# A change to a kernel

A Trainium2 kernel in raw Bass. Each change is traced through the code before it is run; then its result is given, and at the end why.

## The inputs

From the reference program:

~~~python
kernel_name = 'mk_sandwich_d1_jaxref_r4_d31c33'
~~~

The reference program's inputs, by name, type and shape:

~~~text
L0_attn_x: float32 [1, 2048, 1024]
L0_attn_Wq: float32 [1024, 1024]
L0_attn_Wkv: float32 [1024, 512]
L0_attn_Wo: float32 [1024, 1024]
L0_attn_bo: float32 [1024]
L0_ffn_gate_Wq: int32 [2752, 512]
L0_ffn_up_Wq: int32 [2752, 512]
L0_ffn_down_Wq: int32 [1024, 1376]
L0_ffn_gate_scale: float32 [2752, 16]
L0_ffn_gate_zero: float32 [2752, 16]
L0_ffn_up_scale: float32 [2752, 16]
L0_ffn_up_zero: float32 [2752, 16]
L0_ffn_down_scale: float32 [1024, 43]
L0_ffn_down_zero: float32 [1024, 43]
~~~

## The kernel

This version passes the check below. Parts that the changes do not touch are left out, as marked.

~~~python
# ... lines 1 to 3 stand in the diff
P = 128
BANK = 512
F32, F16, BF16, I32 = mybir.dt.float32, mybir.dt.float16, mybir.dt.bfloat16, mybir.dt.int32
ALU = mybir.AluOpType
ACT = mybir.ActivationFunctionType
AX = mybir.AxisListType
EPS = 1e-5
HEADS, GROUPS = 32, 8
QGROUP = 64
FIRST = 4
# ... lines 14 to 19 stand in the diff
MS = QS * QS
MASKED = -1.0e30
LEAST = -3.0e38
def build_constants(nc, ident, identb, causal, ones, sem):
# ... lines 24 to 37 left out
class RowNorm:
    def __init__(self, nc, ctx, sem, name, in_scale, out_scale):
        self.nc = nc
        self.keep, self.root_scale = in_scale ** -2, (in_scale / out_scale) ** 2
        sb = lambda n, s: ctx.enter_context(nc.sbuf_tensor(f"{name}_{n}", s, F32))
        self.stats, self.mv = sb("stats", [P, 2, 2, 6]), sb("mv", [P, 2, 2])
        self.var, self.root, self.rstd = sb("var", [P, 2]), sb("root", [P, 2]), sb("rstd", [P, 2])
        self.stats_done, self.stats_seen, self.aggr_done, self.var_done, self.root_done, self.rstd_done = (
            sem(f"{name}_{n}") for n in
            ("stats_done", "stats_seen", "aggr_done", "var_done", "root_done", "rstd_done"))
# ... lines 48 to 75 left out
def project_qk(nc, x, wq, wkv, ident, x_hi, x_lo, w_hi, w_lo, wv_hi, wv_lo, qk_hi, qk_lo, sem):
    T, D = x.shape
    KC = D // P
    QK = qk_hi.shape[0]
    NB, TILES, COLS = T // BANK, BANK // P, QK // P
    VC = wv_hi.shape[2]
    RING = 5
    WBUF = 4
# ... lines 84 to 87 left out
    w_loaded = [sem(f"b_w_loaded{s}") for s in range(WBUF)]
# ... lines 89 to 94 left out
    with ExitStack() as ctx:
        sb = lambda n, s, d=F32: ctx.enter_context(nc.sbuf_tensor("b_" + n, s, d))
        X, XN = sb("x", [P, TILES, D]), sb("xn", [P, TILES, D])
        W = sb("w", [P, WBUF, D + 2 * VC])
# ... lines 99 to 249 left out
def attend(nc, x_hi, x_lo, wv_hi, wv_lo, qk_hi, qk_lo, v_sb, ident, identb, causal, ones, c_hi, c_lo, sem):
    T = qk_hi.shape[1]
    D = c_hi.shape[1] * P
    HD = D // HEADS
    NT, NB, REP = T // P, T // BANK, HEADS // GROUPS
# ... lines 255 to 259 left out
    VC = wv_hi.shape[2]
# ... lines 261 to 281 left out
    assert sorted((t, u) for parts in visits for t, u, _, _ in parts) == [
        (t, u) for t in range(NT) for u in range(t // TPB + 1)]
# ... lines 284 to 292 left out
    sums = []
    for b in range(NB):
        first, last = first_of[b], last_of[b]
# ... lines 296 to 299 left out
    sums.sort(key=lambda e: e[4])
    SUMS = len(sums)
# ... lines 302 to 323 left out
    with ExitStack() as ctx:
        sb = lambda n, s, d=F32: ctx.enter_context(nc.sbuf_tensor("c_" + n, s, d))
        ps = lambda n, s, d=F32: ctx.enter_context(nc.psum_tensor("c_" + n, s, d))
# ... lines 327 to 333 left out
        S1 = ps("s1", [P, REP, BANK])
# ... lines 335 to 341 left out
        def _(sp):
            def load_stack(g):
                buf = g % 2
                krows = slice(D + g * HD, D + (g + 1) * HD)
                for row, (qs, ks) in enumerate(((qk_hi, qk_hi), (qk_lo, qk_hi), (qk_hi, qk_lo))):
                    part = slice(row * HD, (row + 1) * HD)
# ... lines 348 to 352 left out
            def load_heads(g):
                buf = g % 2
# ... lines 355 to 386 left out
        def _(pe):
            def visit(g, v):
                buf, parts = g % 2, visits[v]
# ... lines 390 to 465 left out
            def half_value_tile(i, half):
                if half == 0 and i >= 2:
                    pe.wait_ge(v_done, i - 1)
                KC = x_hi.shape[1]
# ... lines 470 to 525 left out
        def _(act):
# ... lines 527 to 536 left out
            for g in range(GROUPS):
                for s in range(STEPS):
# ... lines 539 to 543 left out
                    for h in range(REP):
                        act.wait_ge(scores_done, REP * (STEPS * g + s) + h + 1)
                        nc.scalar.activation(prob(g, s, 0, w)[:, h, :], S2[:, h % 2, 0:w], ACT.Exp,
                                             scale=exp_scale).then_inc(exp_done, 1)
# ... lines 548 to 622 left out
        def _(pool):
# ... lines 624 to 652 left out
            for g in range(GROUPS):
                for a, c in pairs:
                    b = steps[a][0]
                    if a == first_of[b]:
                        for earlier, of in cut_at.get(b, []):
                            if g + earlier >= 0:
                                cut_context(g + earlier, of)
# ... lines 660 to 666 stand in the diff
    wo_loaded, bo_loaded = [sem(f"d_wo_loaded{k}") for k in range(KC)], sem("d_bo_loaded")
    wo_cut_hi, wo_cut_lo = sem("d_wo_cut_hi"), sem("d_wo_cut_lo")
    x_loaded, x1_stored = [sem(f"d_x_loaded{s}") for s in range(2)], [sem(f"d_x1_stored{s}") for s in range(2)]
    y_product, y_read, y_normed, x1_done = sem("d_y_product"), sem("d_y_read"), sem("d_y_normed"), sem("d_x1_done")
    norm_done, turned, hi_done, lo_done = sem("d_norm_done"), sem("d_turned"), sem("d_hi_done"), sem("d_lo_done")
    with ExitStack() as ctx:
        sb = lambda n, s, d=F32: ctx.enter_context(nc.sbuf_tensor("d_" + n, s, d))
        WO, BO = sb("wo", [P, 2, D]), sb("bo", [P, D])
# ... lines 675 to 680 left out
        raw = [t[:, s, :] for t in (WO, XN, X1, Y) for s in range(2)]
# ... lines 682 to 686 left out
        def _(sp):
# ... lines 688 to 690 left out
            def store_rows(i):
                for s in range(2):
                    sp.wait_ge(x1_done, 2 * i + s + 1)
                    sp.dma_start(x1_dram[tokens(i, s), :], X1[:, s, :]).then_inc(x1_stored[s], 16)
            for k in range(KC):
                sp.dma_start(raw[k], wo[k * P:(k + 1) * P, :]).then_inc(wo_loaded[k], 16)
            sp.dma_start(BO[:], bo.rearrange("(o n) -> o n", o=1).broadcast_to([P, D])).then_inc(bo_loaded, 16)
            load_rows(0)
# ... lines 699 to 704 stand in the diff
        @block.tensor
        def _(pe):
            def product_chunk(i, s, k):
                ch, cl = (c[:, k, tokens(i, s)] for c in (c_hi, c_lo))
                for stat, w, a, z in ((ch, wo_hi, 1, 0), (ch, wo_lo, 0, 0), (cl, wo_hi, 0, 1)):
                    for n in range(0, D, BANK):
# ... lines 711 to 713 left out
            def product(i, s):
# ... lines 715 to 717 left out
                last.then_inc(y_product, 1)
# ... lines 719 to 740 left out
        def _(dve):
            def read_product(i, s):
                dve.wait_ge(y_product, 2 * i + s + 1)
                nc.vector.scalar_tensor_tensor(Y[:, s, :], YP[:, s, :], 1.0 / (CS * WS), BO[:],
                                               ALU.mult, ALU.add).then_inc(y_read, 1)
            def cut_turned(i):
                for s in range(2):
                    dve.wait_ge(hi_done, 2 * i + s + 1)
                    nc.vector.tensor_tensor(x2_lo[:, :, tokens(i, s)], XT[:, s, :].rearrange("p (c t) -> p c t", t=P),
                                            x2_hi[:, :, tokens(i, s)], ALU.subtract).then_inc(lo_done, 1)
            def body(i, first=False, last=False):
                read_product(i, 1)
                y_norm.on_vector(dve, i, lambda s: dve.wait_ge(y_read, 2 * i + s + 1),
                                 lambda s: Y[:, s, :], lambda s: Y[:, s, :], y_normed)
                if not first:
                    cut_turned(i - 1)
# ... lines 757 to 762 stand in the diff
                                 lambda ap: ap.rearrange("p (j r q two) -> p two j q r", two=2, r=RUNS, q=P // RUNS))
            for k in range(KC):
                dve.wait_ge(wo_cut_hi, k + 1)
                nc.vector.scalar_tensor_tensor(wo_lo[:, k, :], raw[k], WS, wo_hi[:, k, :],
                                               ALU.mult, ALU.subtract).then_inc(wo_cut_lo, 1)
            dve.wait_ge(bo_loaded, 16)
            read_product(0, 0)
            body(0, first=True)
# ... lines 771 to 776 stand in the diff
            def cut_turned(i):
                for s in range(2):
                    act.wait_ge(turned, 2 * i + s + 1)
                    nc.scalar.activation(x2_hi[:, :, tokens(i, s)], XT[:, s, :].rearrange("p (c t) -> p c t", t=P),
                                         ACT.Copy).then_inc(hi_done, 1)
            for k in range(KC):
                act.wait_ge(wo_loaded[k], 16)
                nc.scalar.activation(wo_hi[:, k, :], raw[k], ACT.Copy, scale=WS).then_inc(wo_cut_hi, 1)
            y_norm.on_scalar(act, 0)
            x_norm.on_scalar(act, 0)
            with act.Fori(1, PAIRS) as i:
# ... lines 788 to 793 stand in the diff
            def residual(i, first):
                for s in range(2):
                    if not first:
                        pool.wait_ge(x1_stored[s], 16 * i)
                    pool.wait_ge(x_loaded[s], 16 * i + 16)
                    pool.wait_ge(y_normed, 2 * i + s + 1)
                    nc.gpsimd.tensor_tensor(X1[:, s, :], X[:, s, :], Y[:, s, :], ALU.add).then_inc(x1_done, 1)
# ... lines 801 to 807 stand in the diff
    inter = quantised[0][0].shape[1]
    FULL, REST = inter // P, inter % P
    RUN = QGROUP // 2
# ... lines 811 to 817 stand in the diff
    pairs += [(kind, c) for c in range(4, FULL - 1, 2) for kind in ("gate", "up")] + [("both", FULL - 1)]
    PAIRS = len(pairs)
    units = [(q, p) for q in range(PAIRS) for p in range(NB // 2)]
    def role(q):
        return pairs[q][0]
# ... lines 823 to 829 left out
    AT_START = len(tasks)
# ... lines 831 to 834 left out
    for u in units:
        q, p = u
# ... lines 837 to 844 stand in the diff
                put(u, (None, place, DOWN, number))
    assert sum(1 for t in tasks if t[2] == DOWN) == len(downs)
    AHEAD = (PLAIN - 1, 0)
    ahead = beside[PLAIN - 1, 1][0]
    unit_of = {k: u for u, ks in beside.items() for k in ks}
# ... lines 850 to 861 left out
        return {"gate": tiles(q), "up": [], "both": ["11", "12"], "rest": tiles(q)}[role(q)]
    def hs(q):
        return {"gate": [], "up": tiles(q), "both": ["21", "22"], "rest": tiles(q)}[role(q)]
    def joins(q):
        return ["U2", "U3", "22", "U4", "11", "21", "12"] if fast(q) else []
    def weight_cuts(q):
        return ["W1"] if role(q) == "rest" else ["W1", "S", "W2"] if fast(q) else ["W1", "W2"]
# ... lines 869 to 872 left out
    cut_no = {key: n + 1 for n, key in enumerate((q, name) for q in range(PAIRS) for name in weight_cuts(q))}
# ... lines 874 to 900 left out
    def rows_of_words(task):
        _, _, kind, at = task
# ... lines 903 to 917 left out
    def copies(task):
        _, _, kind, at = task
        if kind == DOWN and downs[at][0] >= FULL // 2:
            return sum(1 + 2 * n // RUN for _, n, _ in down_loads(at))
        return 3 if kind is not None else 2 * (1 + 2 * JC)
    def loaded_by(k):
        return 16 * sum(copies(tasks[i]) for i in range(k % 2, k + 1, 2))
# ... lines 925 to 933 stand in the diff
    h_done, hi_done, lo_done = (sem(f"e_{n}") for n in ("h_done", "hi_done", "lo_done"))
    hi_stored, lo_stored = ([sem(f"e_{n}_stored{s}") for s in range(2)] for n in ("hi", "lo"))
    t_part, t_made, t3_part, t3_made, t_cut_hi, t_cut_lo = (
        sem(f"e_{n}") for n in ("t_part", "t_made", "t3_part", "t3_made", "t_cut_hi", "t_cut_lo"))
# ... lines 938 to 950 stand in the diff
        PS = ctx.enter_context(nc.psum_tensor("e_ps", [P, 8, BANK], F32))
        block = ctx.enter_context(nc.Block())
        P1, U2, U3 = (SUMS[:, i, :] for i in range(3))
# ... lines 954 to 960 stand in the diff
            tok = slice((2 * p + block_of) * BANK, (2 * p + block_of + 1) * BANK)
            return x[:, half * JC:(half + 1) * JC, tok]
        def b_of(p, half, block_of):
            return rows_of(x2_hi, p, half, block_of), rows_of(x2_lo, p, half, block_of)
# ... lines 965 to 990 left out
        def _(sp):
            def load(k):
                slot = k % 2
                if k >= 2:
                    sp.wait_ge(scaled, k - 1)
                _, _, kind, at = tasks[k]
                if kind == DOWN:
                    words, scales, zeros = quantised[DOWN]
                    half = downs[at][1]
                    cols = slice(half * BANK, (half + 1) * BANK)
                    for first, n, row in down_loads(at):
                        g = row // RUN
                        sp.dma_start(RAW[first:first + n, slot, :], words[row:row + n, cols]
                                     ).then_inc(raw_loaded[slot], 16)
                        for table, dst in ((zeros, ZEROS), (scales, SCALES)):
                            if downs[at][0] < FULL // 2:
                                sp.dma_start(dst[:, slot, :], table[g:g + P // RUN, cols].unsqueeze(0)
                                             .broadcast_to([RUN, P // RUN, BANK])).then_inc(raw_loaded[slot], 16)
                            else:
                                for r in range(n // RUN):
                                    sp.dma_start(dst[first + r * RUN:first + (r + 1) * RUN, slot, :],
                                                 table[g + r:g + r + 1, cols].broadcast_to([RUN, BANK])
                                                 ).then_inc(raw_loaded[slot], 16)
                elif kind is not None:
                    words, scales, zeros = quantised[kind]
                    sp.dma_start(RAW[:, slot, :].rearrange("p (j i) -> p j i", j=JC),
                                 words.rearrange("(j p) i -> p j i", p=P)[:, :, at * P:(at + 1) * P]
                                 ).then_inc(raw_loaded[slot], 16)
                    for table, dst in ((zeros, ZEROS), (scales, SCALES)):
                        sp.dma_start(dst[:, slot, :], table[:, at * BANK:(at + 1) * BANK].unsqueeze(0)
                                     .broadcast_to([RUN, P // RUN, BANK])).then_inc(raw_loaded[slot], 16)
                else:
                    for of in (GATE, UP):
                        words, scales, zeros = quantised[of]
                        into = slice(of * REST, (of + 1) * REST)
                        sp.dma_start(RAW[:, slot, :].rearrange("p (j i) -> p j i", j=JC)[:, :, into],
                                     words.rearrange("(j p) i -> p j i", p=P)[:, :, at * P:]
                                     ).then_inc(raw_loaded[slot], 16)
                        for j in range(JC):
                            col = at * BANK + j * REST
                            for table, dst in ((zeros, ZEROS), (scales, SCALES)):
                                sp.dma_start(dst[:, slot, j * P + into.start:j * P + into.stop],
                                             table[:, col:col + REST].unsqueeze(0).broadcast_to([RUN, P // RUN, REST])
                                             ).then_inc(raw_loaded[slot], 16)
            def store_down(number):
                m, half = downs[number]
                n, planes = rows_of_words(tasks[down_task[number]])
                c = 2 * m if planes == 2 else FULL - 1 + m - FULL // 2
                cols = slice(half * BANK, (half + 1) * BANK)
                for buf, done, dram, stored in ((DH, down_hi, wd_hi, down_hi_stored), (DL, down_lo, wd_lo, down_lo_stored)):
# ... lines 1041 to 1047 stand in the diff
                    if k + 2 < len(tasks):
                        load(k + 2)
                q, p = u
                if u == units[-1]:
# ... lines 1052 to 1059 left out
                    for i, (w, h) in enumerate(((wd_hi, h_hi), (wd_lo, h_lo))):
                        sp.dma_start(first.weights(i), w[0:FIRST * P, :].rearrange("(c p) d -> p c d", p=P)
                                     ).then_inc(first.loaded, 16)
# ... lines 1063 to 1073 stand in the diff
                    c, half = output(q, name)
                    n = height(q)
                    at = slice((2 * p + half) * BANK, (2 * p + half + 1) * BANK)
                    sp.wait_ge(hi_done, i + 1)
                    sp.dma_start(h_hi[c * P:c * P + n, at], HH[0:n, i % 2, :]).then_inc(hi_stored[i % 2], 16)
                    sp.wait_ge(lo_done, i + 1)
                    sp.dma_start(h_lo[c * P:c * P + n, at], HL[0:n, i % 2, :]).then_inc(lo_stored[i % 2], 16)
        @block.tensor
        def _(pe):
# ... lines 1083 to 1106 left out
            def strassen(u):
# ... lines 1108 to 1111 left out
                for name, weights, slot, rows in steps:
                    bank_free(u, name)
                    if weights:
                        pe.wait_ge(cut_lo, cut_no[q, weights])
# ... lines 1116 to 1120 left out
            for u in units:
                pe.wait_ge(cut_lo, cut_no[u[0], "W1"])
                (strassen if fast(u[0]) else plain)(u)
        @block.vector
        def _(dve):
            def unpack(k):
                slot, (q, i, kind, at) = k % 2, tasks[k]
                n, planes = rows_of_words(tasks[k])
                if k:
                    dve.wait_ge(shifted, k)
                dve.wait_ge(raw_loaded[slot], loaded_by(k))
                for part, plane, odd in unpacks(tasks[k]):
                    if odd:
                        last = nc.vector.tensor_scalar(NIBBLES[part, plane, :], RAW[part, slot, :], 15, None,
                                                       ALU.bitwise_and)
                    else:
                        last = nc.vector.tensor_scalar(NIBBLES[part, plane, :], RAW[part, slot, :], 4, 15,
# ... lines 1138 to 1144 stand in the diff
                dve.wait_ge(unpacked, k + 1)
                nc.vector.tensor_tensor(W[0:n, i, 0:planes, :], NIBBLES[0:n, 0:planes, :],
                                        ZEROS[0:n, slot, :].unsqueeze(1).broadcast_to([n, planes, BANK]),
                                        ALU.subtract).then_inc(shifted, 1)
            def cut_down(number):
# ... lines 1150 to 1154 left out
                nc.vector.scalar_tensor_tensor(DL[0:n, 0:planes, :], W[0:n, i, 0:planes, :], WS, DH[0:n, 0:planes, :],
                                               ALU.mult, ALU.subtract).then_inc(down_lo, 1)
            def cut(q, name):
                dve.wait_ge(cut_hi, cut_no[q, name])
                (lo, of), (hi, _) = cut_of(name, q, w_lo), cut_of(name, q, w_hi)
                nc.vector.scalar_tensor_tensor(lo, of, GS, hi, ALU.mult, ALU.subtract).then_inc(cut_lo, 1)
            def make_t1_t2(p, j):
# ... lines 1162 to 1167 left out
                nc.vector.tensor_tensor(t1, b12, b11, ALU.subtract).then_inc(t_part, 1)
# ... lines 1169 to 1202 left out
            def gated(u, name):
# ... lines 1204 to 1209 left out
                of, signal, value = tile_of(u, name)
                gate, gate_name = silu_of(q, name)
# ... lines 1212 to 1215 left out
                up = of[n:2 * n, :] if role(q) == "rest" else of
                nc.vector.scalar_tensor_tensor(H[0:n, i % 2, :], up, HS * in_scale, SILU[0:n, p, silu_slot(gate_name), :],
                                               ALU.mult, ALU.mult).then_inc(h_done, 1)
            def join(u, name):
                q, p = u
                no = join_no[u + (name,)]
                of, with_, out = {"U2": ("P6", P1, U2), "U3": ("P7", U2, U3), "22": ("P5", U3, None),
                                  "U4": ("P5", U2, U2), "11": ("P2", P1, None), "21": ("P4", U3, None),
                                  "12": ("P3", U2, None)}[name]
                if name == "U2":
                    dve.wait_ge(copied, copy_no[u])
                if no > 1:
                    dve.wait_ge(joined, no - 1)
                key = u + (name,)
                if name in ("U2", "U3") and u == (PLAIN, 0):
                    dve.wait_ge(t_cut_lo, t_no(0, 4, JC - 1))
                if out is None:
                    out = summed_in(u, name)
                    if key in silu_waits and silu_waits[key]:
                        dve.wait_ge(h_done, silu_waits[key])
                    if key in h_no and h_no[key] > 2:
                        dve.wait_ge(lo_done, h_no[key] - 2)
                dve.wait_ge(product, product_no[u + (of,)])
                nc.vector.tensor_tensor(out, bank(u, of), with_, ALU.add).then_inc(joined, 1)
# ... lines 1240 to 1276 left out
            def strassen(u):
# ... lines 1278 to 1306 left out
                for name in cuts[2:] if p else []:
                    cut(q + 1, name)
                join(u, "12")
# ... lines 1310 to 1318 stand in the diff
                    if k != ahead:
                        unpack(k)
                (strassen if fast(u[0]) else plain)(u)
        @block.scalar
        def _(act):
            def cut(q, name):
                hi, of = cut_of(name, q, w_hi)
                if name == "S":
                    act.wait_ge(summed, sums_before(q) + 3)
                elif name == "W2" and fast(q):
                    act.wait_ge(summed, sums_before(q) + 4)
                else:
                    act.wait_ge(scaled, task_no[q, ("W1", "W2").index(name)] + 1)
                nc.scalar.activation(hi, of, ACT.Copy, scale=GS).then_inc(cut_hi, 1)
            def cut_down(number):
                k = down_task[number]
                n, planes = rows_of_words(tasks[k])
                act.wait_ge(scaled, k + 1)
# ... lines 1337 to 1350 left out
            def silu(u, name):
# ... lines 1352 to 1354 left out
                of, signal, value = tile_of(u, name)
# ... lines 1356 to 1361 left out
            def lead(u, name):
                q, _ = u
                if name not in hs(q):
                    return
                n, i = height(q), h_no[u + (name,)] - 1
                if i >= 2:
                    act.wait_ge(hi_stored[i % 2], 16 * (i // 2))
                    act.wait_ge(lo_done, i - 1)
                act.wait_ge(h_done, i + 1)
                nc.scalar.activation(HH[0:n, i % 2, :], H[0:n, i % 2, :], ACT.Copy).then_inc(hi_done, 1)
# ... lines 1372 to 1406 left out
            def strassen(u):
# ... lines 1408 to 1415 left out
                nc.scalar.activation(P1, bank(u, "P1"), ACT.Copy).then_inc(copied, 1)
# ... lines 1417 to 1433 left out
                lead(u, "21")
                if late:
                    cut_t(1, 4, 3)
                silu(u, "12")
# ... lines 1438 to 1444 stand in the diff
        @block.gpsimd
        def _(pool):
            def scale(k):
                n, planes = rows_of_words(tasks[k])
                w = W[0:n, tasks[k][1], 0:planes, :]
                pool.wait_ge(shifted, k + 1)
                nc.gpsimd.tensor_tensor(w, w, SCALES[0:n, k % 2, :].unsqueeze(1).broadcast_to([n, planes, BANK]), ALU.mult
                                        ).then_inc(scaled, 1)
            def sums(q):
                a11, a12, a21, a22 = W[:, 0, 0, :], W[:, 0, 1, :], W[:, 1, 0, :], W[:, 1, 1, :]
                done = sums_before(q)
                pool.wait_ge(scaled, task_no[q, 1] + 1)
# ... lines 1457 to 1460 left out
                if q > PLAIN:
                    pool.wait_ge(cut_lo, cut_no[q - 1, "S"])
                nc.gpsimd.tensor_tensor(S[:, 0, :], a21, a22, ALU.add).then_inc(summed, 1)
                pool.wait_ge(summed, done + 1)
                nc.gpsimd.tensor_tensor(S[:, 1, :], S[:, 0, :], a11, ALU.subtract).then_inc(summed, 1)
                pool.wait_ge(summed, done + 2)
                nc.gpsimd.tensor_tensor(S[:, 2, :], a12, S[:, 1, :], ALU.subtract).then_inc(summed, 1)
                nc.gpsimd.tensor_tensor(a21, a11, a21, ALU.subtract).then_inc(summed, 1)
            def trail(u, name):
                q, _ = u
                n, i = height(q), h_no[u + (name,)] - 1
                if i >= 2:
                    pool.wait_ge(lo_stored[i % 2], 16 * (i // 2))
# ... lines 1474 to 1480 stand in the diff
                for k in beside.get(u, []):
                    if k != ahead:
                        scale(k)
                if p and q + 1 < PAIRS and fast(q + 1):
                    sums(q + 1)
                for name in hs(q):
                    if u == AHEAD and name == hs(q)[-1]:
                        scale(ahead)
# ... lines 1489 to 1494 stand in the diff
    def weights(self, i):
        return self.tiles[i][:, 0:FIRST * 2 * BANK].rearrange("p (c d) -> p c d", c=FIRST)
# ... lines 1497 to 1503 stand in the diff
    CHUNKS = FULL + 1
    BLOCK = 2 * P
    ROUNDS = T // BLOCK // 2
    APART = 16
    parts = [(FIRST, 8), (8, 12), (12, APART), (APART, FULL)]
    w_loaded, part_loaded = ([sem(f"f_{n}_loaded{i}") for i in range(len(parts))] for n in ("w", "part"))
    h_loaded = [sem(f"f_h_loaded{u}") for u in range(2)]
    x_loaded = [sem(f"f_x_loaded{u}") for u in range(2)]
    stored = [sem(f"f_stored{u}") for u in range(2)]
# ... lines 1513 to 1519 stand in the diff
        norm = RowNorm(nc, ctx, sem, "f_norm", HS * WS, 1.0)
        YP = ctx.enter_context(nc.psum_tensor("f_yp", [P, 2, 2, D], F32))
        block = ctx.enter_context(nc.Block())
# ... lines 1523 to 1529 stand in the diff
                for buf, src in ((H_HI, h_hi), (H_LO, h_lo)):
                    sp.dma_start(buf[:, u, 0:FULL, :], src[0:FULL * P, rows(i, u)].rearrange("(c p) t -> p c t", p=P)
                                 ).then_inc(h_loaded[u], 16)
                    sp.dma_start(buf[0:REST, u, FULL, :], src[FULL * P:, rows(i, u)]).then_inc(h_loaded[u], 16)
# ... lines 1534 to 1536 left out
            def store(i, u):
                sp.wait_ge(added, 4 * i + 2 * u + 2)
                sp.dma_start(out[rows(i, u), :].rearrange("(s p) d -> p s d", p=P), Z[:, u]).then_inc(stored[u], 16)
# ... lines 1540 to 1559 left out
            for u in range(2):
                sp.wait_ge(stored[u], 16 * ROUNDS)
        @block.tensor
        def _(pe):
            def part_product(u, s, c, opening):
# ... lines 1565 to 1569 left out
                for stat, w, a, z in ((hh, wh, 1, 0), (hh, wl, 0, 0), (hl, wh, 0, 1)):
                    for n in range(0, D, BANK):
                        last = nc.tensor.matmul(YP[:, u, s, n:n + BANK], stat, w[:, n:n + BANK],
                                                start=(c == 0 and a == 1), stop=(c == CHUNKS - 1 and z == 1))
                return last
            def arrived(c):
                if c == 0:
# ... lines 1577 to 1583 stand in the diff
                    arrived(c)
                    for u in range(2):
                        for s in range(2):
                            part_product(u, s, c, True)
                arrived(APART)
# ... lines 1589 to 1604 left out
        def _(dve):
            def normalise(i, u, first):
                if not first:
                    dve.wait_ge(stored[u], 16 * i)
# ... lines 1609 to 1614 left out
                    normalise(i, u, False)
        @block.scalar
        def _(act):
# ... lines 1618 to 1628 stand in the diff
        def _(pool):
            for signal, value in stored_before:
# ... lines 1631 to 1638 stand in the diff
                for u in range(2):
                    pool.wait_ge(x_loaded[u], 16 * i + 16)
                    for s in range(2):
# ... lines 1642 to 1644 left out
def sandwich_layer(nc, x, wq, wkv, wo, bo, gate_q, up_q, down_q, gate_s, gate_z, up_s, up_z,
                   down_s, down_z, out):
    T, D = x.shape
    NT, KC = T // P, D // P
    VC = wkv.shape[1] // 2
    QK = D + VC
    inter = gate_q.shape[1]
    qk_hi, qk_lo = (nc.dram_tensor(n, (QK, T), F16).ap() for n in ("qk_hi", "qk_lo"))
    h_hi, h_lo = (nc.dram_tensor(n, (inter, T), F16).ap() for n in ("h_hi", "h_lo"))
    wd_hi, wd_lo = (nc.dram_tensor(n, (inter, D), F16).ap() for n in ("wd_hi", "wd_lo"))
    x1_dram = nc.dram_tensor("x1_dram", (T, D), F32).ap()
    with ExitStack() as whole:
        def sem(name):
            return whole.enter_context(nc.semaphore(name))
        def tensor(stack, name, shape, dtype, side="left"):
            return stack.enter_context(nc.sbuf_tensor(name, shape, dtype, side=side))
# ... lines 1661 to 1668 stand in the diff
                with ExitStack() as stage:
                    w_hi, w_lo = (tensor(stage, n, [P, KC, QK], F16) for n in ("w_hi", "w_lo"))
                    project_qk(nc, x, wq, wkv, ident, c_hi, c_lo, w_hi, w_lo, wv_hi, wv_lo, qk_hi, qk_lo, sem)
# ... lines 1672 to 1684 stand in the diff
def by_turns(rows):
    full = rows // P * P
    return [at + r * (P // RUNS) + q for at in range(0, full, P) for q in range(P // RUNS) for r in range(RUNS)] + list(
        range(full, rows))
def even_then_odd(rows):
    words = by_turns(rows // 2)
# ... lines 1691 to 1695 left out
def kernel(**inputs):
# ... lines 1697 to 1701 left out
    shape = np.shape(inputs["L0_attn_x"])
# ... lines 1703 to 1716 left out
        args.append(nc.dram_tensor(name, a.shape, mybir.dt.from_np(a.dtype), kind="ExternalInput").ap())
# ... lines 1718 to 1721 left out
~~~

## The check

Each version is built for the chip and then run in the instruction-level simulator with its race detector on. The run must end, and the outputs must be finite and agree with the reference within bounds. A version can fail by a data race, a semaphore race, a deadlock, NaN or inf, wrong values, a read of memory that it has not written, or a refusal by the build. The simulator fills memory that was never written with NaN and refuses most reads of bytes that still belong to an earlier tile.

## Change 1, to the kernel above

~~~diff
--- before.py
+++ after.py
@@ -1,3 +1,4 @@
+import math
 from contextlib import ExitStack
 import concourse.bass as bass
 from concourse import mybir
@@ -14,6 +15,7 @@
 RUNS = 4
 XS = 16.0
 WS = 1024.0
+GS = WS / 4
 QS = 16.0
 CS = 64.0
 HS = 16.0
@@ -660,7 +662,7 @@
                     add_pair(g, a, c)
             cut_context(GROUPS - 1, NB - 2)
             cut_context(GROUPS - 1, NB - 1)
-def project_context(nc, c_hi, c_lo, wo, bo, x, x1_dram, ident, x2_hi, x2_lo, sem):
+def project_context(nc, c_hi, c_lo, wo, bo, x, x1_dram, ident, x2_hi, x2_lo, opening, sem):
     KC, T = c_hi.shape[1], c_hi.shape[2]
     D = KC * P
     PAIRS = T // P // 2
@@ -699,6 +701,9 @@
             with sp.Fori(0, PAIRS - 1) as i:
                 store_rows(i)
                 load_rows(i + 1)
+            sp.wait_ge(y_product, 2 * PAIRS)
+            for chunk in range(2):
+                opening.load(sp, chunk)
             store_rows(PAIRS - 1)
             for s in range(2):
                 sp.wait_ge(x1_stored[s], 16 * PAIRS)
@@ -757,6 +762,9 @@
                 if not last:
                     dve.wait_ge(x1_done, 2 * i + 1)
                     read_product(i + 1, 0)
+                else:
+                    dve.wait_ge(y_product, 2 * PAIRS)
+                    opening.unpack(dve)
                 x_norm.on_vector(dve, i, lambda s: dve.wait_ge(x1_done, 2 * i + s + 1), lambda s: X1[:, s, :],
                                  lambda s: XN[:, s, :].rearrange("p (two j q r) -> p two j q r", two=2, r=RUNS, q=P // RUNS),
                                  norm_done,
@@ -771,6 +779,7 @@
             with dve.Fori(1, PAIRS - 1) as i:
                 body(i)
             body(PAIRS - 1, last=True)
+            opening.trail(dve)
             cut_turned(PAIRS - 1)
         @block.scalar
         def _(act):
@@ -788,6 +797,7 @@
                 y_norm.on_scalar(act, i)
                 cut_turned(i - 1)
                 x_norm.on_scalar(act, i)
+            opening.lead(act)
             cut_turned(PAIRS - 1)
         @block.gpsimd
         def _(pool):
@@ -801,7 +811,8 @@
             residual(0, True)
             with pool.Fori(1, PAIRS) as i:
                 residual(i, False)
-def gate_and_up(nc, x2_hi, x2_lo, quantised, wd_hi, wd_lo, h_hi, h_lo, first, sem):
+            opening.scale(pool)
+def gate_and_up(nc, x2_hi, x2_lo, quantised, wd_hi, wd_lo, h_hi, h_lo, opening, first, sem):
     KC, T = x2_hi.shape[1], x2_hi.shape[2]
     D = KC * P
     NB = T // BANK
@@ -811,7 +822,6 @@
     JC = D // 2 // P
     assert FULL % 4 == 1 and REST == QGROUP and NB == 4 and D == 2 * BANK and JC == 4
     GATE, UP, DOWN = range(3)
-    GS = WS / 4
     in_scale = 1.0 / (XS * GS)
     PLAIN = 5
     pairs = [("gate", 0), ("up", 0), ("rest", FULL), ("gate", 2), ("up", 2)]
@@ -837,8 +847,8 @@
         if q + 1 < PAIRS and p < len(tasks_of(q + 1)):
             task_no[q + 1, p] = len(tasks)
             put(u, (q + 1, p) + tasks_of(q + 1)[p])
-        places = [1] if p == 0 and q + 1 < PAIRS and q != PLAIN else [0, 1] if q + 1 == PAIRS else []
-        for place in places:
+        for place in {0: [1] if q + 1 < PAIRS and q != PLAIN else [],
+                      1: [0, 1] if role(q + 1) == "rest" else [0] if q < 3 else []}[p] if q + 1 < PAIRS else []:
             number = sum(1 for t in tasks if t[2] == DOWN)
             if number < len(downs):
                 down_in.setdefault(u, []).append(number)
@@ -925,9 +935,8 @@
     made_beside = {(0, 0): [(0, 0)], (0, 1): [(0, 1)], (1, 0): [(0, 2)], (1, 1): [(0, 3)], (2, 0): [], (2, 1): [],
                    (3, 0): [(1, 0), (1, 1)], (3, 1): [(1, 2), (1, 3)]}
     T_MADE = 3 * 2 * JC
-    raw_loaded = [sem(f"e_raw_loaded{s}") for s in range(2)]
-    unpacked, shifted, scaled, summed = (sem(f"e_{n}") for n in ("unpacked", "shifted", "scaled", "summed"))
-    cut_hi, cut_lo = sem("e_cut_hi"), sem("e_cut_lo")
+    raw_loaded, unpacked, shifted, scaled = opening.raw_loaded, opening.unpacked, opening.shifted, opening.scaled
+    cut_hi, cut_lo, summed = opening.cut_hi, opening.cut_lo, sem("e_summed")
     down_hi, down_lo, down_hi_stored, down_lo_stored = (
         sem(f"e_down_{n}") for n in ("hi", "lo", "hi_stored", "lo_stored"))
     product, copied, joined, silu_done = (sem(f"e_{n}") for n in ("product", "copied", "joined", "silu_done"))
@@ -938,13 +947,10 @@
     counter = {"silu": silu_done, "h": h_done, "join": joined, "copy": copied}
     with ExitStack() as ctx:
         sb = lambda n, s, d=F32: ctx.enter_context(nc.sbuf_tensor("e_" + n, s, d))
-        RAW, NIBBLES = sb("raw", [P, 2, BANK], I32), sb("nibbles", [P, 2, BANK], I32)
-        ZEROS, SCALES = sb("zeros", [P, 2, BANK]), sb("scales", [P, 2, BANK])
-        W, S = sb("w", [P, 2, 2, BANK]), sb("s", [P, 3, BANK])
-        w_hi, w_lo = (sb(n, [P, 2, 7, BANK], F16) for n in ("w_hi", "w_lo"))
+        RAW, NIBBLES, ZEROS, SCALES = opening.raw, opening.nibbles, opening.zeros, opening.scales
+        W, S, SUMS, w_hi, w_lo = opening.w, opening.s, opening.sums, opening.w_hi, opening.w_lo
         t_hi, t_lo = (sb(n, [P, 3, JC, BANK], F16) for n in ("t_hi", "t_lo"))
         t0_hi, t0_lo = (first.tiles[i][:].rearrange("p (t j i) -> p t j i", t=3, j=JC) for i in range(2))
-        SUMS = sb("sums", [P, 3, BANK])
         DH, DL = sb("dh", [P, 2, BANK], F16), sb("dl", [P, 2, BANK], F16)
         SILU, H = sb("silu", [P, 2, 4, BANK]), sb("h", [P, 2, BANK])
         HH, HL = sb("hh", [P, 2, BANK], F16), sb("hl", [P, 2, BANK], F16)
@@ -954,7 +960,7 @@
         A11, A12, S3, A22, S1, S2, S4 = range(7)
         def cut_of(name, q, w):
             if name == "S":
-                return w[:, q % 2, S1:S4 + 1, :], S[:]
+                return w[:, q % 2, S1:S4 + 1, :], S
             i = ("W1", "W2").index(name)
             return w[:, q % 2, 2 * i:2 * i + 2, :], W[:, i]
         def rows_of(x, p, half, block_of):
@@ -1041,7 +1047,7 @@
                     sp.wait_ge(done, number + 1)
                     sp.dma_start(dram[c * P:c * P + n * planes, cols].rearrange("(c p) d -> p c d", c=planes),
                                  buf[0:n, 0:planes, :]).then_inc(stored, 16)
-            for k in range(AT_START + 2):
+            for k in range(AT_START, AT_START + 2):
                 load(k)
             for u in units:
                 for k in beside.get(u, []):
@@ -1063,11 +1069,12 @@
                         for of in range(2):
                             sp.dma_start(first.rows(i, of), h[0:FIRST * P, of * 2 * P:(of + 1) * 2 * P]
                                          .rearrange("(c p) t -> p c t", p=P)).then_inc(first.loaded, 16)
-                if role(q) != "up":
+                downs_first = role(q) != "up" or u in made_beside
+                if downs_first:
                     for number in down_in.get(u, []):
                         store_down(number)
                 for name in hs(q):
-                    if role(q) == "up" and name == hs(q)[2]:
+                    if not downs_first and name == hs(q)[2]:
                         for number in down_in.get(u, []):
                             store_down(number)
                     i = h_no[u + (name,)] - 1
@@ -1138,7 +1145,9 @@
                                                        ALU.logical_shift_right, ALU.bitwise_and)
                 last.then_inc(unpacked, 1)
                 if k >= AT_START:
-                    dve.wait_ge(cut_lo, cut_no[unit_of[k][0], weight_cuts(unit_of[k][0])[-1]])
+                    of, beside_p = unit_of[k]
+                    dve.wait_ge(cut_lo, cut_no[of + 1, "W1"] if kind == DOWN and beside_p and i == 0 else
+                                cut_no[of, weight_cuts(of)[-1]])
                 earlier = [t[3] for t in tasks[:k] if t[2] == DOWN and t[1] == i]
                 if earlier:
                     dve.wait_ge(down_lo, earlier[-1] + 1)
@@ -1310,9 +1319,9 @@
                 gated(u, "12")
                 if role(q) == "both":
                     gated(u, "22")
-            for k in range(AT_START):
+            for k in range(1, AT_START):
                 unpack(k)
-            for name in weight_cuts(0):
+            for name in weight_cuts(0)[1:]:
                 cut(0, name)
             for u in units:
                 for k in beside.get(u, []):
@@ -1438,7 +1447,7 @@
                 lead(u, "12")
                 if role(q) == "both":
                     lead(u, "22")
-            for name in weight_cuts(0):
+            for name in weight_cuts(0)[1:]:
                 cut(0, name)
             for u in units:
                 (strassen if fast(u[0]) else plain)(u)
@@ -1474,7 +1483,7 @@
                 pool.wait_ge(hi_done, i + 1)
                 nc.gpsimd.tensor_tensor(HL[0:n, i % 2, :], H[0:n, i % 2, :], HH[0:n, i % 2, :], ALU.subtract
                                         ).then_inc(lo_done, 1)
-            for k in range(AT_START):
+            for k in range(1, AT_START):
                 scale(k)
             for u in units:
                 q, p = u
@@ -1489,6 +1498,55 @@
                     trail(u, name)
     return ([(of[s], 16 * (len(h_no) // 2)) for of in (hi_stored, lo_stored) for s in range(2)]
             + [(of, 16 * len(downs)) for of in (down_hi_stored, down_lo_stored)])
+class Opening:
+    def __init__(self, nc, sem, gate, c_hi, c_lo):
+        self.nc, self.gate = nc, gate
+        self.raw_loaded = [sem(f"e_raw_loaded{s}") for s in range(2)]
+        self.unpacked, self.shifted, self.scaled, self.cut_hi, self.cut_lo = (
+            sem(f"e_{n}") for n in ("unpacked", "shifted", "scaled", "cut_hi", "cut_lo"))
+        at = [0, 0]
+        def part(of, dims, dtype):
+            size = 2 if dtype == F16 else 4
+            n = math.prod(dims) * size // 2
+            flat = (c_hi, c_lo)[of][:].rearrange("p k t -> p (k t)")[:, at[of]:at[of] + n]
+            at[of] += n
+            names = "abcd"[:len(dims)]
+            return (flat if dtype == F16 else flat.bitcast(dtype)).rearrange(
+                f"p ({' '.join(names)}) -> p {' '.join(names)}", **dict(zip(names, dims)))
+        self.w_hi, self.w_lo = part(0, (2, 7, BANK), F16), part(0, (2, 7, BANK), F16)
+        self.nibbles = part(0, (2, BANK), I32)
+        self.w, self.raw = part(1, (2, 2, BANK), F32), part(1, (2, BANK), I32)
+        self.zeros, self.scales = part(1, (2, BANK), F32), part(1, (2, BANK), F32)
+        self.s, self.sums = part(1, (3, BANK), F32), part(1, (3, BANK), F32)
+    def load(self, sp, chunk):
+        words, scales, zeros = self.gate
+        run = P // RUNS
+        sp.dma_start(self.raw[:, chunk, :].rearrange("p (j i) -> p j i", j=RUNS),
+                     words.rearrange("(j p) i -> p j i", p=P)[:, :, chunk * P:(chunk + 1) * P]
+                     ).then_inc(self.raw_loaded[chunk], 16)
+        for table, dst in ((zeros, self.zeros), (scales, self.scales)):
+            sp.dma_start(dst[:, chunk, :], table[:, chunk * BANK:(chunk + 1) * BANK].unsqueeze(0)
+                         .broadcast_to([run, RUNS, BANK])).then_inc(self.raw_loaded[chunk], 16)
+    def unpack(self, dve):
+        nc = self.nc
+        dve.wait_ge(self.raw_loaded[0], 48)
+        nc.vector.tensor_scalar(self.nibbles[:, 0, :], self.raw[:, 0, :], 4, 15, ALU.logical_shift_right, ALU.bitwise_and)
+        nc.vector.tensor_scalar(self.nibbles[:, 1, :], self.raw[:, 0, :], 15, None, ALU.bitwise_and
+                                ).then_inc(self.unpacked, 1)
+        dve.wait_ge(self.unpacked, 1)
+        nc.vector.tensor_tensor(self.w[:, 0], self.nibbles[:], self.zeros[:, 0, :].unsqueeze(1).broadcast_to([P, 2, BANK]),
+                                ALU.subtract).then_inc(self.shifted, 1)
+    def scale(self, pool):
+        pool.wait_ge(self.shifted, 1)
+        self.nc.gpsimd.tensor_tensor(self.w[:, 0], self.w[:, 0], self.scales[:, 0, :].unsqueeze(1)
+                                     .broadcast_to([P, 2, BANK]), ALU.mult).then_inc(self.scaled, 1)
+    def lead(self, act):
+        act.wait_ge(self.scaled, 1)
+        self.nc.scalar.activation(self.w_hi[:, 0, 0:2, :], self.w[:, 0], ACT.Copy, scale=GS).then_inc(self.cut_hi, 1)
+    def trail(self, dve):
+        dve.wait_ge(self.cut_hi, 1)
+        self.nc.vector.scalar_tensor_tensor(self.w_lo[:, 0, 0:2, :], self.w[:, 0], GS, self.w_hi[:, 0, 0:2, :],
+                                            ALU.mult, ALU.subtract).then_inc(self.cut_lo, 1)
 class First:
     def __init__(self, tiles, loaded):
         self.tiles, self.loaded = tiles, loaded
@@ -1497,7 +1555,7 @@
     def rows(self, i, of):
         at = FIRST * 2 * BANK + of * FIRST * 2 * P
         return self.tiles[i][:, at:at + FIRST * 2 * P].rearrange("p (c t) -> p c t", c=FIRST)
-def project_down(nc, h_hi, h_lo, w_hi, w_lo, first, stored_before, x1_dram, out, sem):
+def project_down(nc, h_hi, h_lo, w_hi, w_lo, c_hi, c_lo, first, stored_before, x1_dram, out, sem):
     D = w_hi.shape[1]
     inter, T = h_hi.shape
     FULL, REST = inter // P, inter % P
@@ -1513,7 +1571,10 @@
     product, normed, added, cleared = sem("f_product"), sem("f_normed"), sem("f_added"), sem("f_cleared")
     with ExitStack() as ctx:
         sb = lambda n, s, d=F32: ctx.enter_context(nc.sbuf_tensor("f_" + n, s, d))
-        wd_hi, wd_lo = (sb(n, [P, CHUNKS - FIRST, D], F16) for n in ("wd_hi", "wd_lo"))
+        MOST = T * c_hi.shape[1] // D
+        wd = [c[:].rearrange("p k t -> p (k t)").rearrange("p (c d) -> p c d", d=D) for c in (c_hi, c_lo)]
+        wd_end = [sb(n, [P, CHUNKS - FIRST - MOST, D], F16) for n in ("wd_end_hi", "wd_end_lo")]
+        assert APART < FIRST + MOST < FULL
         H_HI, H_LO = (sb(n, [P, 2, CHUNKS, BLOCK], F16) for n in ("h_hi", "h_lo"))
         X = sb("x", [P, 2, 2, D])
         Z = sb("z", [P, 2, 2, D])
@@ -1523,7 +1584,9 @@
         def rows(i, u):
             return bass.ds((2 * i + u) * BLOCK, BLOCK)
         def weights(i, c):
-            return first.weights(i)[:, c] if c < FIRST else (wd_hi, wd_lo)[i][:, c - FIRST]
+            if c < FIRST:
+                return first.weights(i)[:, c]
+            return wd[i][:, c - FIRST] if c < FIRST + MOST else wd_end[i][:, c - FIRST - MOST]
         @block.sync
         def _(sp):
             def load_h(i, u):
@@ -1577,7 +1640,7 @@
                     pe.wait_ge(first.loaded, 16 * 6)
                 for i, (start, end) in enumerate(parts):
                     if c == start:
-                        pe.wait_ge(w_loaded[i], 16 * (4 if end == FULL else 2))
+                        pe.wait_ge(w_loaded[i], 16 * (6 if end == FULL else 2))
                         pe.wait_ge(part_loaded[i], 16 * (8 if end == FULL else 4))
             def first_round():
                 for c in range(APART):
@@ -1618,11 +1681,14 @@
             for signal, value in stored_before:
                 act.wait_ge(signal, value)
             for i, (start, end) in enumerate(parts):
-                for buf, src in ((wd_hi, w_hi), (wd_lo, w_lo)):
-                    act.dma_start(buf[:, start - FIRST:end - FIRST, :],
-                                  src[start * P:end * P, :].rearrange("(c p) d -> p c d", p=P)).then_inc(w_loaded[i], 16)
+                for buf, over, src in zip(wd, wd_end, (w_hi, w_lo)):
+                    most = min(end, FIRST + MOST)
+                    act.dma_start(buf[:, start - FIRST:most - FIRST, :],
+                                  src[start * P:most * P, :].rearrange("(c p) d -> p c d", p=P)).then_inc(w_loaded[i], 16)
                     if end == FULL:
-                        act.dma_start(buf[0:REST, FULL - FIRST, :], src[FULL * P:, :]).then_inc(w_loaded[i], 16)
+                        act.dma_start(over[:, 0:end - most, :], src[most * P:end * P, :]
+                                      .rearrange("(c p) d -> p c d", p=P)).then_inc(w_loaded[i], 16)
+                        act.dma_start(over[0:REST, end - most, :], src[FULL * P:, :]).then_inc(w_loaded[i], 16)
             with act.Fori(0, 2 * ROUNDS) as r:
                 norm.on_scalar(act, r)
         @block.gpsimd
@@ -1631,8 +1697,8 @@
                 pool.wait_ge(signal, value)
             for h in (H_HI, H_LO):
                 nc.gpsimd.memset(h[REST:P, :, FULL, :], 0.0)
-            for w in (wd_hi, wd_lo):
-                last = nc.gpsimd.memset(w[REST:P, FULL - FIRST, :], 0.0)
+            for w in wd_end:
+                last = nc.gpsimd.memset(w[REST:P, FULL - FIRST - MOST, :], 0.0)
             last.then_inc(cleared, 1)
             pool.wait_ge(cleared, 1)
             with pool.Fori(0, ROUNDS) as i:
@@ -1661,8 +1727,9 @@
         ident, identb = tensor(whole, "ident", [P, P], F32), tensor(whole, "identb", [P, P], BF16)
         causal, ones = tensor(whole, "causal", [P, P], BF16), tensor(whole, "ones", [P, D // HEADS], F32)
         build_constants(nc, ident, identb, causal, ones, sem)
+        c_hi, c_lo = (tensor(whole, n, [P, KC, T], F16) for n in ("c_hi", "c_lo"))
+        opening = Opening(nc, sem, (gate_q, gate_s, gate_z), c_hi, c_lo)
         with ExitStack() as context:
-            c_hi, c_lo = (tensor(context, n, [P, KC, T], F16) for n in ("c_hi", "c_lo"))
             with ExitStack() as attention:
                 v_sb = tensor(attention, "v_sb", [P, NT, VC], F32, "right")
                 wv_hi, wv_lo = (tensor(attention, n, [P, KC, VC], F16, "right") for n in ("wv_hi", "wv_lo"))
@@ -1672,13 +1739,13 @@
                 attend(nc, c_hi, c_lo, wv_hi, wv_lo, qk_hi, qk_lo, v_sb, ident, identb, causal, ones, c_hi, c_lo, sem)
             ffn = whole.enter_context(ExitStack())
             x2_hi, x2_lo = (tensor(ffn, n, [P, KC, T], F16, "right") for n in ("x2_hi", "x2_lo"))
-            project_context(nc, c_hi, c_lo, wo, bo, x, x1_dram, ident, x2_hi, x2_lo, sem)
+            project_context(nc, c_hi, c_lo, wo, bo, x, x1_dram, ident, x2_hi, x2_lo, opening, sem)
         first = First([tensor(whole, n, [P, FIRST * (2 * BANK + 4 * P)], F16) for n in ("first_hi", "first_lo")],
                       sem("first_loaded"))
         stored = gate_and_up(nc, x2_hi, x2_lo, ((gate_q, gate_s, gate_z), (up_q, up_s, up_z), (down_q, down_s, down_z)),
-                             wd_hi, wd_lo, h_hi, h_lo, first, sem)
+                             wd_hi, wd_lo, h_hi, h_lo, opening, first, sem)
         ffn.close()
-        project_down(nc, h_hi, h_lo, wd_hi, wd_lo, first, stored, x1_dram, out, sem)
+        project_down(nc, h_hi, h_lo, wd_hi, wd_lo, c_hi, c_lo, first, stored, x1_dram, out, sem)
 INPUTS = ["L0_attn_x", "L0_attn_Wq", "L0_attn_Wkv", "L0_attn_Wo", "L0_attn_bo", "L0_ffn_gate_Wq", "L0_ffn_up_Wq",
           "L0_ffn_down_Wq", "L0_ffn_gate_scale", "L0_ffn_gate_zero", "L0_ffn_up_scale", "L0_ffn_up_zero",
           "L0_ffn_down_scale", "L0_ffn_down_zero"]
~~~

### Trace

1. The diff, in order.
   - `GS` moves to module level with the value `WS / 4`.
   - `project_context` takes `opening`. SP issues two chunk loads after `y_product` 2*PAIRS. DVE unpacks in the last `body` and trails after it. ACT leads after its loop and Pool scales after its loop.
   - `gate_and_up` changes where DOWN tasks are placed. It takes semaphores and buffers from `opening`, drops the e_ buffers, starts loads at AT_START, starts unpack and scale at 1, starts cuts at `[1:]`, changes one W-overwrite wait and moves `store_down` earlier in some units.
   - `Opening` carves ten views out of c_hi and c_lo.
   - `project_down` puts most of wd in c_hi/c_lo and the tail in `wd_end`.
   - `sandwich_layer` gives c_hi/c_lo the lifetime of `whole`.

2. Sizes. NB == 4 gives T = 2048, and D = 1024, so KC = 8. Each c tensor holds 16384 fp16 per partition (32 KiB). Part 0: w_hi 7168 + w_lo 7168 + nibbles 2048 = 16384. Part 1: w 4096, raw 2048, zeros 2048, scales 2048, s 3072, sums 3072 = 16384. Both fill exactly. Every fp32/int32 offset is an even fp16 count, so 4-byte aligned, as the Trainium skill's SBUF page requires of an operand start.

3. SBUF space in `gate_and_up`, bytes per partition: constants 512+256+256+128 = 1152; c 65536; x2 65536; first 24576; t_hi/t_lo 24576; DH/DL 4096; SILU 16384; H 4096; HH/HL 4096. Total 210048, against about 208 KiB. It fits. The removed e_ buffers sum to 4+4+4+4+8+6+28+6 = 64 KiB, the same as the c tensors now kept.

4. Does the early load overwrite c while PE still reads it? PAIRS = 8. SP does `sp.wait_ge(y_product, 2 * PAIRS)`, i.e. 16, and `last.then_inc(y_product, 1)` sits on the last matmul of each product. The TensorE page says matmuls complete in program order, so 16 means every read of c is over. DVE waits for 16 as well before writing nibbles into c_hi. ACT's write of w_hi follows through shifted 1 and scaled 1. Closed.

5. Can those waits form a cycle? SP reaches the loads after `store_rows(6)` and `load_rows(7)`. DVE has issued `read_product(7, 1)` and y_norm for pair 7 before `opening.unpack`, so Pool's `residual(7)` and then `scale` can proceed. ACT runs `x_norm.on_scalar` for 7 before `lead`; DVE runs x_norm after unpack and before `trail`, so neither blocks the other. `trail` needs cut_hi 1 from `lead`, which needs scaled 1, which needs shifted 1. The delayed `store_rows(7)` blocks nobody who feeds y_product 16. No cycle.

6. Do the early results match what task 0 would have done? Three DMAs per chunk give 48 on `raw_loaded[chunk]`, matching `copies` = 3. run = 32, RUNS = 4 = JC, and source and destination shapes equal those in `load`. Unpack waits 48 and shifts after `unpacked` 1. Cut W1 goes to `w_hi[:, 0, 0:2, :]`, as `cut_of` gives for q = 0. Counts after the stage: unpacked, shifted, scaled, cut_hi and cut_lo are 1 each. Then `unpack(1)` waits shifted 1 and raw_loaded[1] 48, and `cut(0, "W2")` is number 2. `load(2)` refills slot 0 only after scaled 1, behind all reads of raw, zeros and scales 0. `tasks_of`, the plane order in `unpacks` and the loop that makes AT_START are left out; the printed slot rule `k % 2` and pair 0 ("gate", 0) agree with two opening tasks.

7. DOWN placement. APART < 20 < FULL and FULL % 4 == 1 fit FULL = 21, hence PAIRS = 5 + 16 + 1 = 22. Old places: 20 for p = 0 and 4 at q = 21, at most 24. New: p = 0 for q = 0..20 except 5 gives 20; p = 1 gives 1 (q = 0), 2 (q = 1, next role "rest"), 1 (q = 2). Total 24, so the assert still holds. `role(q + 1)` is evaluated only when q + 1 < PAIRS.

8. Can a DOWN at place 0 destroy weights still wanted? In unit (0, 1), W[:, 0] holds pair 1's W1. The new wait is `cut_no[of + 1, "W1"]` on cut_lo, which follows cut_hi, so both readers are finished. The second DOWN of (1, 1) goes to W[:, 1], free after pair 1's W2 and then the cut of the DOWN of (1, 0), for which it waits down_lo through `earlier`, and pair 2 uses W1 only. The next writer, task (3, 0), finds place 0 in `earlier` and waits down_lo. The write is ordered.

9. Can DVE block itself on that wait? The unpack runs before `plain((0, 1))`, so `cut(1, "W1")` must be issued in `plain((0, 0))`. That body is left out. Its task belongs to unit (0, 0), and the visible `cuts[2:] if p` in strassen, which leaves the first two names to other lines, fits one cut per half. No printed line contradicts it.

10. Single-buffered DH/DL with two DOWNs in (1, 1): if both cuts precede the leads, SP must store the first DOWN before h. `downs_first = role(q) != "up" or u in made_beside` does that for (1, 0) and (1, 1), while (4, p) and fast "up" units keep `hs(q)[2]`. SP loads two ahead and no unit has more than two tasks, so each unit's loads are issued before its stores can stall. The order inside `plain` is unseen, yet the edit fits the need.

11. `project_down`. MOST = 16. Parts (4,8), (8,12), (12,16) load two DMAs each; (16,21) loads c[12:16], over[0:1] and over[0:64, 1] per tensor, six in all, matching `16 * (6 ...)`. `weights` sends c = 20 to index 0 and c = 21 to index 1; the memset covers index 1, partitions 64 to 127. Do these loads overrun Opening views still in use? ACT first waits every `stored_before`. The final h stores follow the last products, so PE's reads of w_hi/w_lo are finished, and so are the last W cuts, whose `cut_lo` PE waits for before those products.

12. Forecast: the printed orderings hold. The riskiest new access is the DMA into `raw` over c_lo, closed by `sp.wait_ge(y_product, 2 * PAIRS)`. The remaining exposure is a deadlock hidden in `plain`, from the early W1 wait or the store order. A pass is the likelier result.

Verdict before the run: it passes the check (chance of passing: 80 in 100).

### Result

The version passed the check. It also gave the right result on a Trainium2 chip.

## Why change 1 passed

A near version deadlocked:

~~~text
DeadlockException: Deadlock detected!
simulate(): machine quiescent with 6 timeline(s) still parked — deadlock:
  Core 0: ACT waits for SP, SP waits for ACT.
  The program has branches, so an instruction said to be still to come may never run.
  Core 0: ACT is stuck at I-24677 (EventSemaphore, just before kernel.py:1348): e_down_hi_stored (Sem207) is 48 and must be >= 64. SP I-17658 (DMACopy, kernel.py:1048) would add 16, but comes 4 instructions after I-17650, where SP is stuck; 20 more instructions would add to it.
[cut]
~~~

From that version to this one:

~~~diff
--- before.py
+++ after.py
@@ -1070,9 +1070,10 @@
                             sp.dma_start(first.rows(i, of), h[0:FIRST * P, of * 2 * P:(of + 1) * 2 * P]
                                          .rearrange("(c p) t -> p c t", p=P)).then_inc(first.loaded, 16)
-                if role(q) != "up":
+                downs_first = role(q) != "up" or u in made_beside
+                if downs_first:
                     for number in down_in.get(u, []):
                         store_down(number)
                 for name in hs(q):
-                    if role(q) == "up" and name == hs(q)[2]:
+                    if not downs_first and name == hs(q)[2]:
                         for number in down_in.get(u, []):
                             store_down(number)
~~~

The easiest place to break was the SP order in unit (1, 1). Counting places with the new rule, units (0, 0), (0, 1) and (1, 0) get DOWN numbers 0, 1 and 2, and (1, 1) gets two, 3 and 4. `DH` and `DL` have a single buffer, so ACT cannot cut number 4 until SP has stored number 3.

The near version shows this. ACT was stuck because `e_down_hi_stored` "is 48 and must be >= 64". At 16 per store, three downs (0 to 2) had been stored and four were wanted, so number 3 was missing. Its store was still ahead of SP, at I-17658, four instructions after the stuck I-17650.

In that version a "up" unit stored its downs only at `hs(q)[2]`, after two h tiles. Likely SP sat on a wait such as `sp.wait_ge(hi_done, i + 1)` for one of those tiles, whose increment comes from ACT's `lead`, queued behind the down cut. The message gives the cycle but not SP's semaphore.

`downs_first = role(q) != "up" or u in made_beside` includes (1, 0) and (1, 1), so SP stores number 3 before any h tile. The deciding rule comes from code and message: on in-order queues a single buffer's store must not stand behind work that follows its next overwrite.

The trace in hindsight. The forecast was right. Step 10 decided it: it names the two downs of (1, 1), the single-buffered `DH`/`DL` and the need to store before h, which is the near version's deadlock. Step 12 ranks the DMA into `raw` as the riskiest access; that one is closed, and step 12 still lists store order as an exposure.

Step 1 miscounts: `Opening` carves nine views out of c_hi and c_lo, three in c_hi and six in c_lo, not ten; nothing later rests on that number. Steps 9 and 10 rested on the left-out body of `plain`, step 6 on left-out task lines. Step 7 inferred FULL = 21; its old and new totals of 24 recount. The simulator run settles that the early W1 wait does not block DVE and that the store order ends. The separate chip run gave right results.

To carry over. When a schedule change puts two tasks that share a single buffer into one unit, check that the storing queue issues the first task's store before any wait whose increment the cutting engine makes only after it refills that buffer.
